# A change to a kernel

A Trainium2 kernel in raw Bass. Each change is traced through the code before it is run; then its result is given, and at the end why.

## The inputs

From the reference program:

~~~python
kernel_name = 'mk_sandwich_d2_jaxref_r8_17b099'
~~~

The reference program's inputs, by name, type and shape:

~~~text
L0_attn_x: float32 [16, 512, 128]
L0_attn_Wq: float32 [128, 128]
L0_attn_bq: float32 [128]
L0_attn_Wkd: float32 [128, 64]
L0_attn_bkd: float32 [64]
L0_attn_Wku: float32 [32, 256]
L0_attn_bku: float32 [256]
L0_attn_Wo: float32 [128, 128]
L0_attn_bo: float32 [128]
L0_ffn_g1: float32 [128]
L0_ffn_be1: float32 [128]
L0_ffn_mix_w: float32 [128, 128]
L0_ffn_mix_b: float32 [128]
L0_ffn_g2: float32 [128]
L0_ffn_be2: float32 [128]
L0_ffn_router_w: float32 [128, 8]
L0_ffn_w1: float32 [8, 128, 512]
L0_ffn_b1: float32 [8, 512]
L0_ffn_w2: float32 [8, 512, 128]
L0_ffn_b2: float32 [8, 128]
L1_attn_Wq: float32 [128, 128]
L1_attn_Wk: float32 [128, 128]
L1_attn_Wv: float32 [128, 128]
L1_attn_Wo: float32 [128, 128]
L1_ffn_gate_w: float32 [14, 128]
L1_ffn_w1: float32 [14, 128, 256]
L1_ffn_b1: float32 [14, 256]
L1_ffn_w2: float32 [14, 256, 128]
L1_ffn_b2: float32 [14, 128]
~~~

## The kernel

This version passes the check below. Parts that the changes do not touch are left out, as marked.

~~~python
from contextlib import ExitStack
import concourse.bass as bass
from concourse import mybir
F32 = mybir.dt.float32
BF16 = mybir.dt.bfloat16
I32 = mybir.dt.int32
U32 = mybir.dt.uint32
ALU = mybir.AluOpType
ACT = mybir.ActivationFunctionType
AX = mybir.AxisListType.X
P = 128
B, T, C = 16, 512, 128
H, D = 16, 8
TT = T // P
# ... lines 15 to 17 left out
NB = 3
# ... lines 19 to 21 left out
SLOTS = TT * (H // 4)
GROUPS = 2 * SLOTS
MAX_GROUPS = [(qt, h0, n) for qt, n in ((0, 4), (1, 2), (2, 1), (3, 1)) for h0 in range(0, 8, n)]
MG = len(MAX_GROUPS)
MAX_PER_SLOT = [3, 3, 3, 3, 3, 3, 2, 2]
NEG = -1e30
LOADS = 16 * 4
WRITES = 16 * 3
def has(b):
    return not isinstance(b, int) or 0 <= b < B
def begun(count):
    return not isinstance(count, int) or count > 0
class Attention:
    def __init__(self, stack, ctx, nc, x_sb):
        def sb(name, shape, dt=F32):
            return stack.enter_context(nc.sbuf_tensor(name, shape, dt))
        def sem(name):
            return ctx.enter_context(nc.semaphore(name))
        self.x = x_sb
        self.q_stack = sb("q_stack", [P, NB, PAIRS, T], BF16)
        self.k_stack = sb("k_stack", [P, NB, 2, PAIRS, T], BF16)
        self.v_aug = sb("v_aug", [P, NB, TT, H, 32])
        self.probs = sb("probs", [P, 4, 2, T])
        self.xn = sb("xn", [P, TT, C])
        self.xn_t = sb("xn_t", [P, T])
        self.gelu = sb("gelu", [64, T])
        self.part = sb("part", [P, 2, 3, T], BF16)
        self.full = sb("full", [P, 2, T])
        self.rest = sb("rest", [P, T])
# ... lines 51 to 53 left out
        self.max_t = sb("max_t", [24, 2, T], BF16)
        self.quad = sb("quad", [P, T])
        self.recip = sb("recip", [P, TT, 4])
        self.heads_out = sb("heads_out", [P, TT, H, D])
        self.heads_t = sb("heads_t", [P, T])
        self.y = sb("y", [P, TT, C])
        self.stats = sb("stats", [P, 2, TT, 6])
        self.mean_var = sb("mean_var", [P, 2, TT, 2])
# ... lines 62 to 68 stand in the diff
            "gelu_full gelu_ready q_full q_ready k_full k_ready".split())
        (self.first_ready, self.rest_ready, self.mid_ready, self.parts_ready, self.v_full, self.v_ready,
         self.parts_written) = (sem(name) for name in
            "first_ready rest_ready mid_ready parts_ready v_full v_ready parts_written".split())
        (self.stack_loaded, self.max_full, self.max_taken, self.max_step, self.max_parts,
         self.maxt_full) = (sem(name) for name in
            "stack_loaded max_full max_taken max_step max_parts maxt_full".split())
        (self.maxt_ready, self.max_written, self.max_loaded, self.scores_full, self.probs_ready,
         self.pv_done) = (sem(name) for name in
            "maxt_ready max_written max_loaded scores_full probs_ready pv_done".split())
        (self.quad_ready, self.outt_full, self.out_recip, self.out_ready, self.headst_full,
         self.headst_ready) = (sem(name) for name in
# ... lines 81 to 88 stand in the diff
    for n in MAX_PER_SLOT * 2:
        out.append(order[:n])
        order = order[n:]
    assert not order
    return out
def sweep(eng, body, first):
    lo, hi = 4, B - 3
    for n in range(first, lo):
# ... lines 97 to 100 left out
    for n in range(hi, B + 3):
        body(n, n % NB)
def attention_tensor(pe, nc, A, W, R, Q=None):
    mm, tr = nc.tensor.matmul, nc.tensor.transpose
    layer = R.layer
    first = layer * B
    schedule = max_schedule()
    misc16 = W.misc[:, :].bitcast(BF16)
    def body(n, turn):
        now = n + first
        cur, nxt, new = turn, (turn + 1) % NB, (turn + 2) % NB
# ... lines 112 to 120 left out
        def scores(slot, half_of_quad):
            j, kt = divmod(slot, TT)
            pair, g = 2 * j + half_of_quad, 2 * slot + half_of_quad
            if slot == 0 and half_of_quad == 0:
                pe.wait_ge(A.max_loaded, 64 * now + 32)
            if slot == SLOTS // 2 and half_of_quad == 0:
                pe.wait_ge(A.max_loaded, 64 * now + 64)
            if begun(GROUPS * now + g - 1):
# ... lines 129 to 139 stand in the diff
            if kt == 0:
                if begun(TT * at + j):
# ... lines 142 to 148 stand in the diff
                              A.v_aug[:, buf, kt, 4 * j + c, :],
                              A.probs[:, g % 4, half, 0:T - kt * P],
                              start=(kt == 0), stop=(kt == TT - 1))
                last.then_inc(A.pv_done, 1)
        def max_group(ph, g):
# ... lines 154 to 160 left out
            bank = W.m_ps[:, g % 2, 0:heads * keys].rearrange("p (h k) -> p h k", h=heads)
            mm(bank[:, :, keys - P:keys], W.ident16[:, :],
               W.causal[:, :].unsqueeze(1).to_broadcast([P, heads, P]), start=True, stop=False,
               skip_group_check=True)
            for h in range(h0, h0 + heads):
                half, pair = h // 4, 4 * ph + h % 4
                last = mm(bank[:, h - h0, :], A.q_stack[:, nxt, pair, qt * P:(qt + 1) * P],
                          A.k_stack[:, nxt, half, pair, 0:keys], start=False,
                          stop=(h == h0 + heads - 1), skip_group_check=True)
            last.then_inc(A.max_full, 1)
        def max_turned(ph, at):
            misc_is_free()
            pe.wait_ge(A.max_parts, 2 * at + ph + 1)
# ... lines 174 to 178 left out
        def heads_turned(j, at):
            misc_is_free()
            pe.wait_ge(A.quad_ready, TT * at + j + 1)
# ... lines 182 to 192 left out
        def project_latent():
            misc_is_free()
            pe.wait_ge(A.xnt_ready, now + 3)
            mm(W.misc[0:64, :], W.wkd[:, :], A.xn_t[:, :], start=True, stop=True).then_inc(A.gelu_full, 1)
            return A.gelu_ready, now + 3
        def project_q():
            misc_is_free()
            pe.wait_ge(A.xnt_ready, now + 3)
            mm(W.misc[:, :], W.wq[layer][:, :], A.xn_t[:, :], start=True, stop=True).then_inc(A.q_full, 1)
# ... lines 202 to 237 left out
        for slot in range(SLOTS):
# ... lines 239 to 260 left out
            if slot > 0 and has(n):
                weigh(slot - 1, now, cur)
# ... lines 263 to 279 left out
            if slot == 7 and has(n - 3):
                misc_is_free()
                free = route_ranks(pe, nc, R, W, n - 3)
            if slot == 8 and has(n - 1):
                free = finish_y()
# ... lines 285 to 291 stand in the diff
                misc_is_free()
                free = route_turn_rows(pe, nc, R, W, n - 2, nxt)
            if slot == 13 and has(n - 2):
                misc_is_free()
                free = route_logits(pe, nc, R, W, n - 2)
    sweep(pe, body, -2 if layer == 0 else -3)
def attention_scalar(act, nc, A, W, R, Q=None):
    do = nc.scalar.activation
    layer = R.layer
    first = layer * B
    def body(n, turn):
        now = n + first
        def exps(slot, i):
            kt, g = slot % TT, 2 * slot + i
            act.wait_ge(A.scores_full, GROUPS * now + g + 1)
            if begun(GROUPS * now + g - 3):
                act.wait_ge(A.pv_done, GROUPS * now + g - 3)
            do(A.probs[:, g % 4, :, 0:T - kt * P], W.s_ps[:, 2 * (g % 2):2 * (g % 2) + 2, 0:T - kt * P],
               ACT.Exp, scale=SCALE).then_inc(A.probs_ready, 1)
        def take_quad(j, at):
            act.wait_ge(A.pv_done, GROUPS * at + 8 * (j + 1))
            if begun(TT * at + j):
                act.wait_ge(A.outt_full, TT * at + j)
            do(A.quad[:, :], W.o_ps[:, :], ACT.Copy).then_inc(A.quad_ready, 1)
        def take_turned_max(ph, at):
            act.wait_ge(A.maxt_full, 2 * at + ph + 1)
            if begun(16 * (2 * (at - 1) + ph + 1)):
                act.wait_ge(A.max_written, 16 * (2 * (at - 1) + ph + 1))
            do(A.max_t[:, ph, :], W.misc[0:24, 0:T // 2].bitcast(BF16), ACT.Copy).then_inc(A.maxt_ready, 1)
# ... lines 321 to 334 left out
        for slot in range(SLOTS):
# ... lines 336 to 339 left out
            if slot == 9 and has(n - 1) and layer == 1:
                act.wait_ge(A.y_full, now)
                if begun(now - 1):
                    act.wait_ge(A.x_ready, now - 1)
                do(A.y[:, :, :].rearrange("p t c -> p (t c)"), W.misc[:, :], ACT.Copy).then_inc(A.y_ready, 1)
            if slot == 12 and has(n + 2):
                act.wait_ge(A.v_full, now + 3)
                if begun(GROUPS * now):
                    act.wait_ge(A.pv_done, GROUPS * now)
# ... lines 349 to 372 left out
            if slot == 2 and has(n - 2):
                act.wait_ge(A.x_ready, n - 1 + layer * B)
                act.sem_inc(W.passed, 1)
# ... lines 376 to 396 left out
def attention_vector(dve, nc, A, W, R, Q=None):
    v = nc.vector
    layer = R.layer
    first = layer * B
    schedule = max_schedule()
    def body(n, turn):
        now = n + first
        cur, nxt, new = turn, (turn + 1) % NB, (turn + 2) % NB
# ... lines 405 to 413 left out
        def split_max(ph):
            src, part, rest = A.neg_max[:, ph, :, :], A.max_part[:, ph], A.max_rest[:, :, :]
# ... lines 416 to 421 left out
            v.tensor_tensor(rest, src, part[:, :, 0, :], ALU.subtract).then_inc(A.max_step, 1)
            dve.wait_ge(A.max_step, steps + 2)
            v.tensor_copy(part[:, :, 1, :], rest).then_inc(A.max_step, 1)
            dve.wait_ge(A.max_step, steps + 3)
            v.tensor_tensor(part[:, :, 2, :], rest, part[:, :, 1, :], ALU.subtract).then_inc(A.max_parts, 1)
        def take_heads(j, at):
            quad = W.misc[:, :].rearrange("p (t h c) -> p t h c", t=TT, h=4)
            dve.wait_ge(A.outt_full, TT * at + j + 1)
            if j == 0:
                if begun(at):
                    dve.wait_ge(A.headst_full, at)
            v.reciprocal(A.recip[:, :, :], quad[:, :, :, D]).then_inc(A.out_recip, 1)
            dve.wait_ge(A.out_recip, TT * at + j + 1)
            v.tensor_tensor(A.heads_out[:, :, 4 * j:4 * j + 4, :], quad[:, :, :, 0:D],
                            A.recip[:, :, :].unsqueeze(3).to_broadcast([P, TT, 4, D]),
                            ALU.mult).then_inc(A.out_ready, 1)
        def mean_var(src, k, stats_sem, var_sem, count):
# ... lines 439 to 442 left out
            dve.sem_inc(W.passed, 1)
# ... lines 444 to 451 left out
        def add_attention():
# ... lines 453 to 455 left out
            last.then_inc(A.x_ready, 1)
        def x_in(t):
            return A.x[:, (n + 2) * TT + t, :]
        for slot in range(SLOTS):
# ... lines 460 to 470 left out
            if slot == 0 and has(n + 2) and layer == 0:
                W.wait_for_x(dve, layer, n + 2)
                if begun(now + 2):
                    dve.wait_ge(A.xn_rstd, now + 2)
                    dve.sem_inc(W.passed, 1)
                mean_var(x_in, 0, A.xn_stats, A.xn_var, now + 3)
                dve.wait_ge(A.xn_var, now + 3)
                v.tensor_scalar(A.minus_mean[:, bass.ds((n + 2) * TT, TT)], A.mean_var[:, 0, :, 0], -1.0, None,
                                ALU.mult).then_inc(A.mean_kept, 1)
            if slot == 1 and has(n + 2):
                dve.wait_ge(A.xn_rstd, now + 3)
                if layer == 0:
                    dve.wait_ge(A.mean_kept, n + 3)
# ... lines 484 to 486 left out
            if slot in (6, 8) and has(n + 2):
                which = 0 if slot == 6 else 1
                dve.wait_ge(A.rest_ready, 2 * (now + 2) + which + 1)
                v.tensor_copy(A.part[:, which, 1, :], A.rest[:, :]).then_inc(A.mid_ready, 1)
# ... lines 491 to 502 left out
            if slot == 1 and isinstance(n, int) and n == -2:
                v.memset(A.k_stack[64:P, :, 0, :, :].bitcast(F32), 0.0)
                v.memset(A.k_stack[0:64, :, 1, :, :].bitcast(F32), 0.0).then_inc(A.rows_set, 1)
            if slot == 3 and has(n - 2):
                route.x_norm(n - 2, nxt)
            if slot == 5 and has(n - 3):
                route.choose(n - 3)
            if slot == 7 and has(n - 3):
                route.place(n - 3, cur)
# ... lines 512 to 515 left out
                collect_sum(dve, nc, Q, W, n + 3, parts=((slot - 11) // 2,))
            if slot == 15 and has(n + 3) and layer == 1:
                collect_add(dve, nc, Q, A, n + 3)
    route = RouteVector(dve, nc, R, A, W)
    v.memset(R.seen[:, :], 0.0).then_inc(R.seen_ready, 1)
    sweep(dve, body, -2 if layer == 0 else -3)
def attention_gpsimd(pool, nc, A, W, R, Q=None):
    g_ = nc.gpsimd
    layer = R.layer
    first = layer * B
    def body(n, turn):
        now = n + first
        cur, nxt = turn, (turn + 1) % NB
        def rstd(k, var_sem, rstd_sem, count, step_sem):
            pool.wait_ge(var_sem, count)
            pool.sem_inc(W.passed, 1)
            if k == 0 and layer == 0:
                g_.tensor_scalar(A.rstd[:, k, :], A.mean_var[:, k, :, 1], EPS, None, ALU.add).then_inc(step_sem, 1)
            else:
                g_.tensor_scalar(A.rstd[:, k, :], A.square_sum[:, k, :], 1.0 / C, EPS, ALU.mult,
                                 ALU.add).then_inc(step_sem, 1)
            pool.wait_ge(step_sem, count)
            g_.tensor_tensor(A.rstd[:, k, :], A.rstd[:, k, :], W.minus_half[:, 0:TT], ALU.pow).then_inc(rstd_sem, 1)
        def first_part(which, ready):
            pool.wait_ge(ready, now + 3)
            if begun(now + 2):
                pool.wait_ge(A.parts_written, 2 * WRITES * (now + 2))
                pool.sem_inc(W.passed, 1)
            g_.tensor_copy(A.part[:, which, 0, :], A.full[:, which, :]).then_inc(A.first_ready, 1)
        def rest(which):
            pool.wait_ge(A.first_ready, 2 * (now + 2) + which + 1)
            if begun(2 * (now + 2) + which):
                pool.wait_ge(A.parts_ready, 2 * (now + 2) + which)
            g_.tensor_tensor(A.rest[:, :], A.full[:, which, :], A.part[:, which, 0, :],
                             ALU.subtract).then_inc(A.rest_ready, 1)
        def last_part(which):
# ... lines 552 to 566 stand in the diff
                    pool.wait_ge(A.x_ready, now - 1)
                    pool.sem_inc(W.passed, 1)
                rstd(1, A.y_var, A.y_rstd, now, A.y_eps)
            if slot == 4 and has(n - 2) and layer == 0:
# ... lines 571 to 592 stand in the diff
def attention_sync(sp, nc, A, W, R, Q, X):
    layer = R.layer
    first = layer * B
    wide = PAIRS * T
    def body(n, turn):
        now = n + first
        cur, nxt, new = turn, (turn + 1) % NB, (turn + 2) % NB
        def maxima(ph, at, buf):
            sp.wait_ge(A.maxt_ready, 2 * at + ph + 1)
            sp.sem_inc(W.passed, 1)
            if begun(32 * (2 * at + ph)):
                sp.wait_ge(A.max_loaded, 32 * (2 * at + ph))
                sp.sem_inc(W.passed, 1)
            sp.dma_start(W.max_dram[ph], A.max_t[:, ph, :]).then_inc(A.max_written, 16)
            sp.wait_ge(A.max_written, 16 * (2 * at + ph + 1))
            sp.sem_inc(W.passed, 1)
            for half in range(2):
                sp.dma_start(
                    A.q_stack[64 * half + MAX_ROW:64 * half + MAX_ROW + 3, buf, 4 * ph:4 * ph + 4, :],
                    W.max_dram[ph].rearrange("(s h p) t -> h s p t", s=3, h=2)[half],
                ).then_inc(A.max_loaded, 16)
        def write_parts(which):
            sp.wait_ge(A.parts_ready, 2 * (now + 2) + which + 1)
            sp.sem_inc(W.passed, 1)
# ... lines 617 to 625 left out
        if isinstance(n, int) and n == B + 1:
            sp.wait_ge(A.scores_full, GROUPS * (first + B))
# ... lines 628 to 632 left out
        if has(n - 2):
            b, src = n - 2, R.total[:, :, :] if layer == 0 else R.rows[:, nxt, :, 0:C]
            if layer == 1:
                sp.wait_ge(R.rows_ready, b + 1)
                sp.sem_inc(W.passed, 1)
                sp.dma_start(W.kept[b].rearrange("(t p) c -> p t c", p=P), src).then_inc(R.kept_written, 16)
        if has(n + 2) and begun(LOADS * (now + 2)):
            sp.wait_ge(A.stack_loaded, LOADS * (now + 2))
            sp.sem_inc(W.passed, 1)
        if has(n + 2):
            write_parts(0)
        if has(n - 2) and layer == 0:
            sp.wait_ge(R.sum_ready, b + 1)
            sp.sem_inc(W.passed, 1)
# ... lines 647 to 651 left out
        if has(n + 2):
            sp.wait_ge(A.parts_written, 2 * WRITES * (now + 3))
            sp.sem_inc(W.passed, 1)
            if begun(GROUPS * now):
                sp.wait_ge(A.scores_full, GROUPS * now)
                sp.sem_inc(W.passed, 1)
            if isinstance(n, int) and n == -2:
                sp.wait_ge(A.rows_set, layer + 1)
            for half in range(2):
                rows = slice(64 * half, 64 * half + 64)
                sp.dma_start(A.q_stack[rows, new, :, :], W.stack_dram[0, :, half]).then_inc(A.stack_loaded, 16)
                sp.dma_start(A.k_stack[rows, new, half, :, :], W.stack_dram[1, :, half]).then_inc(A.stack_loaded, 16)
    spare = W.sorted_in[R.n * REGION:R.n * REGION + R.n * P, :].rearrange("(e p) c -> p e c", p=P)
    sp.dma_start(spare[:, :, 0:C], spread(W.zeros[:, :], 1, [P, R.n, C])).then_inc(R.zeroed, 16)
    sp.dma_start(spare[:, :, C:ROW], W.spare[:, 0:R.n, :]).then_inc(R.zeroed, 16)
    if begun(first):
        sp.wait_ge(A.x_ready, first)
        sp.sem_inc(W.passed, 1)
    sp.dma_start(W.stack_dram[0, ALIBI_ROW:64], W.q_rows).then_inc(A.rows_written, 16)
    sp.dma_start(W.stack_dram[1, ALIBI_ROW:64], W.k_rows[layer]).then_inc(A.rows_written, 16)
    sp.wait_ge(A.rows_written, 32 * (layer + 1))
    sp.sem_inc(W.passed, 1)
# ... lines 674 to 680 left out
class Routing:
    def __init__(self, ctx, nc, bufs, layer, experts, width, table_steps, earlier_loads):
        self.layer, self.n, self.width = layer, experts, width
# ... lines 684 to 688 left out
        def sb(name, shape):
            return ctx.enter_context(nc.sbuf_tensor(f"{name}{layer}", shape, F32))
        def sem(name):
            return ctx.enter_context(nc.semaphore(f"r{layer}_{name}"))
# ... lines 693 to 710 left out
        (self.place_step, self.choice_step, self.var, self.rstd_ready, self.eps_added, self.step, self.rows_ready) = (sem(name) for name in
            "place_step choice_step var rstd_ready eps_added step rows_ready".split())
        (self.ft_full, self.ft_ready, self.logits_full, self.less_ready, self.exp_ready,
         self.chosen_ready) = (sem(name) for name in
            "ft_full ft_ready logits_full less_ready exp_ready chosen_ready".split())
        (self.ranks_full, self.ranks_taken, self.row_ready, self.seen_ready, self.scattered,
         self.kept_written) = (sem(name) for name in
            "ranks_full ranks_taken row_ready seen_ready scattered kept_written".split())
        (self.got_step, self.got_var, self.got_eps, self.got_rstd_ready,
         self.x_collected) = (sem(name) for name in
            "got_step got_var got_eps got_rstd_ready x_collected".split())
        (self.padded, self.zeroed) = (sem(name) for name in
            "padded zeroed".split())
        if layer == 0:
            (self.n_ready, self.gain_step, self.gain_ready, self.total_ready, self.nt_full) = (sem(name) for name in
                "n_ready gain_step gain_ready total_ready nt_full".split())
            (self.nt_ready, self.mix_full, self.sum_ready) = (sem(name) for name in
                "nt_ready mix_full sum_ready".split())
        self.got_loaded = [ctx.enter_context(nc.semaphore(f"r{layer}_got_loaded{i}")) for i in range(layer + 1)]
        self.kept_loaded = [ctx.enter_context(nc.semaphore(f"r{layer}_kept_loaded{i}")) for i in range(layer + 1)]
def table_events(ctx, nc):
    names = "table_step counts_full tiles_ready cum_full marks_ready table_full table_ready pad_ready"
    return {name: ctx.enter_context(nc.semaphore("r_" + name)) for name in names.split()}
def routing_buffers(ctx, nc):
    def sb(name, shape, dt=F32):
        return ctx.enter_context(nc.sbuf_tensor("route_" + name, shape, dt))
# ... lines 737 to 754 left out
def spread(ap, axis, shape):
    return ap.unsqueeze(axis).to_broadcast(shape)
def tiles_mean_var(dve, nc, R, src, stats, mean_var, step_sem, count, var_sem):
# ... lines 758 to 761 left out
    dve.sem_inc(R.passed, 1)
# ... lines 763 to 770 left out
class RouteVector:
    CHOICE_STEPS = (8, 11)
    def __init__(self, dve, nc, R, A, W):
        self.dve, self.nc, self.R, self.A, self.W = dve, nc, R, A, W
    def x_norm(self, b, turn):
        dve, nc, R, A = self.dve, self.nc, self.R, self.A
# ... lines 777 to 788 left out
        dve, nc, R, W = self.dve, self.nc, self.R, self.W
# ... lines 790 to 799 left out
    def logits(self, b):
        dve, nc, R, W = self.dve, self.nc, self.R, self.W
        E = R.n
# ... lines 803 to 809 left out
    def choose(self, b):
        dve, nc, R = self.dve, self.nc, self.R
# ... lines 812 to 819 left out
        v.tensor_tensor(prob, prob, spread(R.sum[:, :], 2, [P, TT, E]), ALU.mult).then_inc(R.choice_step, 1)
        dve.wait_ge(R.choice_step, step + 3)
        dve.sem_inc(R.passed, 1)
# ... lines 823 to 826 left out
        dve.sem_inc(R.passed, 1)
# ... lines 828 to 833 left out
        v.tensor_tensor(R.hot[:, :, :, 0:E],
                        self.W.numbers[:, 0:E].unsqueeze(1).unsqueeze(1).to_broadcast([P, TT, TOP, E]),
                        spread(R.best_f[:, :, :], 3, [P, TT, TOP, E]), ALU.is_equal).then_inc(R.choice_step, 1)
# ... lines 837 to 852 left out
        dve, nc, R, W = self.dve, self.nc, self.R, self.W
# ... lines 854 to 858 left out
    def place(self, b, turn):
        dve, nc, R, W = self.dve, self.nc, self.R, self.W
# ... lines 861 to 863 left out
        v.tensor_tensor(R.hot_rank[:, :, :, 0:E], R.hot[:, :, :, 0:E],
                        spread(R.rank[:, :, 0:E], 2, [P, TT, TOP, E]), ALU.mult).then_inc(R.place_step, 1)
# ... lines 866 to 876 left out
def route_gpsimd_rstd(pool, nc, R, W, b, k):
    g_ = nc.gpsimd
# ... lines 879 to 891 left out
def route_gpsimd_gain(pool, nc, R, W, b):
    g_ = nc.gpsimd
# ... lines 894 to 912 left out
def route_gpsimd_rows(pool, nc, R, W, b, turn):
    pool.wait_ge(R.rstd_ready, 2 * b + 2)
    nc.gpsimd.tensor_tensor(R.rows[:, turn, :, 0:C], R.total[:, :, :], spread(R.rstd[:, 2, :], 2, [P, TT, C]),
                            ALU.mult).then_inc(R.rows_ready, 1)
# ... lines 917 to 935 left out
def route_logits(pe, nc, R, W, b):
    E = R.n
# ... lines 938 to 946 left out
def route_ranks(pe, nc, R, W, b):
    mm, E = nc.tensor.matmul, R.n
# ... lines 949 to 955 left out
    mm(ranks, W.ones16[:, :], spread(R.seen[:, 0:E], 1, [P, TT, E]), start=False, stop=True,
       skip_group_check=True).then_inc(R.ranks_full, 1)
    return R.ranks_taken, b + 1
def route_square_sums(act, nc, R, b, k, src, bias):
    earlier = R.norms * b + k
# ... lines 961 to 984 left out
def scatter(pool, nc, R, W, b, turn, k):
    t, j = divmod(k, TOP)
    if k == 0:
        pool.wait_ge(R.row_ready, b + 1)
        pool.sem_inc(W.passed, 1)
        pool.wait_ge(R.rows_ready, b + 1)
        pool.sem_inc(W.passed, 1)
    pool.indirect_dma_start(W.sorted_in, bass.IndirectOffsetOnAxis(ap=R.row[:, turn, t, j:j + 1], axis=0),
                            R.rows[:, turn, t, :], None).then_inc(R.scattered, 16)
COLLECT_STEPS = 4
def collect_sum(dve, nc, R, W, b, buf=0, use=None, parts=(0, 1)):
# ... lines 996 to 998 left out
    use = b if use is None else use
# ... lines 1000 to 1015 left out
def collect_add(dve, nc, R, A, b, buf=0):
# ... lines 1017 to 1030 left out
def collect_load(sp, R, W, b, buf=0, bufs=1):
# ... lines 1032 to 1037 left out
class Experts:
    def __init__(self, stack, nc, R, events, before):
        F, n = R.width, R.n
        def sb(name, shape, dt=F32):
            return stack.enter_context(nc.sbuf_tensor(f"x{R.layer}_{name}", shape, dt))
# ... lines 1043 to 1057 left out
        self.before = before
def tile_events(ctx, nc):
    def sem(name):
        return ctx.enter_context(nc.semaphore("x_" + name))
    names = "weights_loaded turned_full turned_ready up_full w1_copied hidden_ready down_full out_ready"
    events = {name: sem(name) for name in names.split()}
    events["rows_loaded"] = [sem(f"rows_loaded{i}") for i in range(4)]
    events["copied"] = [sem(f"copied{i}") for i in range(2)]
    events["out_written"] = [sem(f"out_written{i}") for i in range(4)]
# ... lines 1067 to 1087 left out
def experts_tensor(pe, nc, R, X, W):
    mm, tr = nc.tensor.matmul, nc.tensor.transpose
# ... lines 1090 to 1122 left out
def experts_scalar(act, nc, R, X, W):
    func = ACT.Silu if R.layer == 0 else ACT.Gelu
    act.wait_ge(*R.weights_there)
    def body(s, k, i4):
# ... lines 1127 to 1137 left out
        if is_slot(R, s + 4) and k % 2 == 1:
            e = expert_of(act, R, s + 4)
            if begun(c - 3):
                act.wait_ge(X.out_ready, c - 3)
                act.sem_inc(W.passed, 1)
            first = R.width if R.layer == 0 else 0
# ... lines 1144 to 1146 left out
def experts_vector(dve, nc, R, X, W):
# ... lines 1148 to 1150 left out
    def body(s, k, i4):
# ... lines 1152 to 1164 left out
        if is_slot(R, s - 1):
            b = (k - 1) % 4
            dve.wait_ge(X.down_full, c)
            if begun(s - 4):
                dve.wait_ge(X.out_written[b], 4 * X.before + 16 * (i4 + (k - 1) // 4))
                dve.sem_inc(W.passed, 1)
# ... lines 1171 to 1176 left out
def experts_gpsimd(pool, nc, R, X, W):
    pool.wait_ge(*R.weights_there)
    def body(s, k, i4):
        c = s + X.before
        if is_slot(R, s + 3) and R.layer == 0 and k % 2 == 0:
            e = expert_of(pool, R, s + 3)
            if begun(c - 4):
                pool.wait_ge(X.up_full, c - 4)
                pool.sem_inc(W.passed, 1)
            nc.gpsimd.tensor_copy(X.tile[:, (k + 3) % 8, 0:R.width], X.weights[:, bass.ds(e, 1), 0:R.width]
                                  .rearrange("p a f -> p (a f)")).then_inc(X.w1_copied, 1)
        if is_slot(R, s - 1):
            b = (k - 1) % 4
            pool.wait_ge(X.out_ready, c)
            pool.sem_inc(W.passed, 1)
# ... lines 1192 to 1196 left out
def experts_sync(sp, nc, R, X, W):
    def body(s, k, i4):
        c = s + X.before
        if is_slot(R, s + AHEAD):
            row = sp.value_load(R.table[0:1, 1, bass.ds(s + AHEAD, 1)], min_val=0,
                                max_val=R.n * REGION + (R.n - 1) * P)
            if begun(s + AHEAD - 3):
                sp.wait_ge(X.turned_full, c + AHEAD - 3)
                sp.sem_inc(W.passed, 1)
            if begun(s - 2):
                sp.wait_ge(X.out_ready, c - 2)
                sp.sem_inc(W.passed, 1)
# ... lines 1209 to 1211 left out
def table_tensor(pe, nc, R, W):
    mm = nc.tensor.matmul
    E, S = R.n, R.slots
    pe.wait_ge(R.seen_ready, B + 1)
    mm(W.misc[0:E, 0:1], R.seen[:, 0:E], W.ones16[:, 0:1], start=True, stop=True)
    mm(W.misc[:, 8:8 + E], W.ones16[:, :], R.seen[:, 0:E], start=True, stop=True).then_inc(R.counts_full, 1)
    pe.wait_ge(R.tiles_ready, R.layer + 1)
    mm(W.misc[0:E, 64:65], W.upto[0:E, 0:E], R.tiles[0:E, 1:2], start=True, stop=True).then_inc(R.cum_full, 1)
    pe.wait_ge(R.marks_ready, R.layer + 1)
    mm(W.misc[0:1, 128:128 + S], W.ones32[0:E, 0:1], R.marks[0:E, 0:S], start=True, stop=True)
    mm(W.misc[0:1, 320:320 + S], R.tiles[0:E, 1:2], R.marks[0:E, 0:S], start=True, stop=True).then_inc(R.table_full, 1)
def table_vector(dve, nc, R, W):
    v = nc.vector
    E, S = R.n, R.slots
# ... lines 1226 to 1229 left out
    v.tensor_scalar(R.pad_row[:, 0:E], R.rank[:, 0, 0:E], W.partition[:, 0:1], None, ALU.add).then_inc(R.pad_ready, 1)
# ... lines 1231 to 1238 left out
    v.tensor_scalar(R.marks[0:E, 0:S], W.numbers[0:E, 0:S], R.tiles[0:E, 2:3], None, ALU.is_ge).then_inc(R.marks_ready, 1)
    dve.wait_ge(R.table_full, R.layer + 1)
    expert, before = R.table_f[0:1, 0, 0:S], R.table_f[0:1, 1, 0:S]
    v.tensor_copy(expert, W.misc[0:1, 128:128 + S]).then_inc(R.table_step, 1)
    dve.wait_ge(R.table_step, step + 5)
    v.tensor_tensor(before, W.numbers[0:1, 0:S], W.misc[0:1, 320:320 + S], ALU.subtract).then_inc(R.table_step, 1)
    dve.wait_ge(R.table_step, step + 6)
    v.tensor_scalar(before, before, float(P), None, ALU.mult).then_inc(R.table_step, 1)
    dve.wait_ge(R.table_step, step + 7)
    v.scalar_tensor_tensor(before, expert, float(REGION), before, ALU.mult, ALU.add).then_inc(R.table_step, 1)
# ... lines 1249 to 1251 left out
def table_gpsimd(pool, nc, A, R, W):
    pool.wait_ge(A.pv_done, GROUPS * B * (R.layer + 1))
    nc.gpsimd.memset(W.pads[:, 0:R.n, :], 0.0).then_inc(W.pads_set, 1)
    pool.wait_ge(W.pads_set, 2 * R.layer + 1)
    pool.sem_inc(W.passed, 1)
    nc.gpsimd.tensor_scalar(W.pads[:, 0:R.n, C:C + 1], W.numbers[:, 0:R.n].unsqueeze(2), 2.0 * P, W.token_first[:, 1:2],
                            ALU.mult, ALU.add).then_inc(W.pads_set, 1)
# ... lines 1259 to 1261 left out
        pool.indirect_dma_start(W.sorted_in, bass.IndirectOffsetOnAxis(ap=R.pad_row[:, e:e + 1], axis=0),
                                W.pads[:, e, :], None).then_inc(R.padded, 16)
def table_wait(eng, R, loads=False):
    eng.wait_ge(R.table_ready, R.layer + 1)
    if loads:
        eng.wait_ge(R.scattered, MOVES * B)
# ... lines 1268 to 1289 left out
def fold_tensor(pe, nc, W):
    mm = nc.tensor.matmul
# ... lines 1292 to 1294 left out
    mm(W.s_ps[:, 0, 2 * C:2 * C + 8], column(4), W.router[0][:, :], start=True, stop=True,
       skip_group_check=True).then_inc(W.fold_full, 1)
def fold_vector(dve, nc, W):
# ... lines 1298 to 1306 left out
    v.tensor_scalar(W.mix[:, :], W.mix[:, :], W.columns[:, 2:3], None, ALU.mult).then_inc(W.fold_step, 1)
    v.tensor_scalar(W.router[0][:, :], W.router[0][:, :], W.columns[:, 3:4], None, ALU.mult).then_inc(W.fold_step, 1)
# ... lines 1309 to 1314 left out
    v.tensor_scalar(W.row_means[:, :], W.row_means[:, :], 1.0 / C, None, ALU.mult).then_inc(W.fold_step, 1)
# ... lines 1316 to 1319 left out
def number_experts(dve, nc, R, X, W):
    dve.wait_ge(X.weights_loaded, R.weights_loads)
    nc.vector.tensor_copy(X.weights[:, :, X.number], W.numbers[:, 0:R.n]).then_inc(W.experts_numbered, 1)
def fold_experts_tensor(pe, nc, R, X, W):
    pe.wait_ge(X.weights_loaded, R.weights_loads)
    for e in range(R.n):
        for f in range(R.chunks):
            last = nc.tensor.matmul(W.s_ps[:, 0, e * R.chunks + f:e * R.chunks + f + 1], X.w1[:, e, f * P:(f + 1) * P],
                                    W.columns[:, 4:5], start=True, stop=True, skip_group_check=True)
    last.then_inc(W.experts_full, 1)
def fold_experts_vector(dve, nc, R, X, W):
    dve.wait_ge(W.experts_full, 1)
    bias = X.tail[:, :, R.chunks * C:R.chunks * (C + 1)]
    nc.vector.tensor_tensor(bias, bias, W.s_ps[:, 0, 0:R.n * R.chunks].rearrange("p (e f) -> p e f", f=R.chunks),
                            ALU.add)
    nc.vector.tensor_scalar(X.w1[:, :, :], X.w1[:, :, :], W.columns[:, 3:4], None,
# ... lines 1336 to 1351 stand in the diff
            return ctx.enter_context(nc.semaphore(name))
        class W:
            pass
        loads = []
        def sb(stack, name, shape, dt=F32):
            return stack.enter_context(nc.sbuf_tensor(name + "_sb", shape, dt))
        def constant(name, ap, rows=None):
            if rows is not None:
                ap = ap.partition_broadcast(rows)
            tile = sb(ctx, name, list(ap.shape), ap.dtype)
            loads.append((tile, ap))
            return tile
        x_sb = sb(ctx, "x", [P, TILES, C])
        (W.ident, W.ident16, W.causal, W.before, W.ones16, W.ones32) = (constant(name, consts[name]) for name in
# ... lines 1366 to 1371 stand in the diff
        W.wo = [constant(f"wo{i}", weights[f"wo{i}"]) for i in range(2)]
        W.router = [constant(f"router{i}", weights[f"router{i}"]) for i in range(2)]
        (W.wkd, W.wku, W.wk1, W.wv1, W.bq, W.bk) = (constant(name, weights[name]) for name in
            "wkd wku wk1 wv1 bq bk".split())
        (W.bkd, W.mix) = (constant(name, weights[name]) for name in
            "bkd mix".split())
        (W.bo, W.be1, W.mix_b) = (constant(name, weights[name], P) for name in
            "bo be1 mix_b".split())
        W.columns, W.row_means, W.router_bias = sb(ctx, "columns", [P, 5]), sb(ctx, "row_means", [P, 5]), sb(ctx, "router_bias", [1, 8])
        for k, name in enumerate("bv be1 g1 g2 be2".split()):
            loads.append((W.columns[:, k:k + 1], weights[name].unsqueeze(1)))
        W.q_rows, W.k_rows = consts["q_rows"], consts["k_rows"]
        W.experts = weights["experts"]
        def dram(name, shape, dt=F32):
            return nc.dram_tensor(name, shape, dt, kind="Internal").ap()
        W.stack_dram = dram("stack_dram", [2, 64, 2, PAIRS, T], BF16)
        W.max_dram = dram("max_dram", [2, 24, T], BF16)
        W.kept = dram("kept_dram", [B, T, C])
        W.sorted_in = dram("sorted_in", [MAX_E * (REGION + P), ROW])
        W.token_out = dram("token_out", [TOP * B * T + 4 * MAX_E * P, C])
        W.s_ps = ctx.enter_context(nc.psum_tensor("s_ps", [P, 4, T], F32))
        W.m_ps = ctx.enter_context(nc.psum_tensor("m_ps", [P, 2, T], F32))
        W.o_ps = ctx.enter_context(nc.psum_tensor("o_ps", [P, T], F32))
        W.misc = ctx.enter_context(nc.psum_tensor("misc", [P, T], F32))
        constants_loaded, x_first, x_rest, stored = (sem(s) for s in ("constants_loaded", "x_first", "x_rest", "stored"))
        W.passed, W.token_set, W.pads_set = sem("passed"), sem("token_set"), sem("pads_set")
        W.fold_full, W.fold_step, W.folded = (sem(s) for s in
            ("fold_full", "fold_step", "folded"))
        W.experts_full, W.experts_folded, W.experts_numbered = sem("experts_full"), sem("experts_folded"), sem("experts_numbered")
# ... lines 1401 to 1405 left out
        R = []
        for layer in range(2):
# ... lines 1408 to 1414 left out
        for layer in range(2):
# ... lines 1416 to 1421 left out
        def wait_for_x(eng, layer, b):
            if layer == 1:
                eng.wait_ge(R[0].x_collected, b + 1)
                eng.sem_inc(W.passed, 1)
# ... lines 1426 to 1429 left out
        W.wait_for_x = wait_for_x
        x_view = x.rearrange("b (t p) c -> p (b t) c", p=P)
        out_view = out.rearrange("b (t p) c -> p (b t) c", p=P)
        block = ctx.enter_context(nc.Block())
        @block.sync
        def _(sp):
            for b in range(2):
                sp.dma_start(x_sb[:, b * TT:(b + 1) * TT, :], x_view[:, b * TT:(b + 1) * TT, :]).then_inc(x_first, 16)
            for tile, ap in loads[0::2]:
# ... lines 1439 to 1445 stand in the diff
                experts_sync(sp, nc, R[layer], X[layer], W)
                experts_done(sp, R[layer], X[layer])
            def body(b, k, i):
                if has(b + 1):
                    collect_load(sp, R[1], W, b + 1, (k + 1) % 2, 2)
                if has(b - 1):
                    sp.wait_ge(R[1].x_collected, b)
                    sp.sem_inc(W.passed, 1)
# ... lines 1454 to 1457 left out
            sp.wait_ge(stored, 16 * B)
# ... lines 1459 to 1500 left out
                    collect_sum(dve, nc, R[1], W, b, k % 2, i + k // 2)
                    collect_add(dve, nc, R[1], A, b, k % 2)
            final_sweep(dve, body)
        @block.gpsimd
# ... lines 1505 to 1510 stand in the diff
                table_wait(pool, R[layer])
                experts_gpsimd(pool, nc, R[layer], X[layer], W)
            def body(b, k, i):
                if has(b):
# ... lines 1515 to 1524 left out
def shape_constants(np, bf16):
    at = np.arange(P)
    q_rows = np.zeros((16, 2, PAIRS, T))
    q_rows[0:3] = 1
    k_rows = np.zeros((2, 16, 2, PAIRS, T))
# ... lines 1530 to 1532 left out
    for half in range(2):
        bias = slopes[half::2][:, None] * np.arange(T)[None, :] / SCALE
# ... lines 1535 to 1539 left out
    return dict(
        ident=np.eye(P, dtype=f), ident16=np.eye(P).astype(bf16),
        causal=np.where(at[None, :] > at[:, None], NEG, 0.0).astype(bf16),
        before=(at[:, None] < at[None, :]).astype(bf16), ones16=np.ones((P, P)).astype(bf16),
        ones32=np.ones((P, 2), f), zeros=np.zeros((P, C), f),
        upto=(np.arange(MAX_E)[:, None] <= np.arange(MAX_E)[None, :]).astype(f),
        partition=at[:, None].astype(f), numbers=np.tile(np.arange(slots, dtype=f), (P, 1)),
# ... lines 1547 to 1584 left out
~~~

## The check

Each version is built for the chip and then run in the instruction-level simulator with its race detector on. The run must end, and the outputs must be finite and agree with the reference within bounds. A version can fail by a data race, a semaphore race, a deadlock, NaN or inf, wrong values, a read of memory that it has not written, or a refusal by the build. The simulator fills memory that was never written with NaN and refuses most reads of bytes that still belong to an earlier tile.

## Change 1, to the kernel above

~~~diff
--- before.py
+++ after.py
@@ -62,7 +62,7 @@
         self.rstd = sb("rstd", [P, 2, TT])
         self.minus_mean = sb("minus_mean", [P, TILES])
         self.square_sum = sb("square_sum", [P, 2, TT])
-        self.mean_kept = sem("mean_kept")
+        self.mean_kept, self.probs_masked = sem("mean_kept"), sem("probs_masked")
         (self.xn_stats, self.xn_var, self.xn_rstd, self.xn_ready, self.xnt_full, self.xnt_ready) = (sem(name) for name in
             "xn_stats xn_var xn_rstd xn_ready xnt_full xnt_ready".split())
         (self.gelu_full, self.gelu_ready, self.q_full, self.q_ready, self.k_full, self.k_ready) = (sem(name) for name in
@@ -81,8 +81,8 @@
             "quad_ready outt_full out_recip out_ready headst_full headst_ready".split())
         (self.y_full, self.y_ready, self.y_stats, self.y_var, self.y_rstd, self.y_normed) = (sem(name) for name in
             "y_full y_ready y_stats y_var y_rstd y_normed".split())
-        (self.x_ready, self.xn_eps, self.y_eps, self.v_zeroed, self.v_set, self.rows_set, self.rows_written) = (sem(name) for name in
-            "x_ready xn_eps y_eps v_zeroed v_set rows_set rows_written".split())
+        (self.x_ready, self.xn_eps, self.y_eps, self.v_set, self.rows_set, self.rows_written) = (sem(name) for name in
+            "x_ready xn_eps y_eps v_set rows_set rows_written".split())
 def max_schedule():
     order = [(ph, g) for ph in range(2) for g in range(MG)]
     out = []
@@ -129,11 +129,9 @@
                 pe.wait_ge(A.probs_ready, GROUPS * now + g - 1)
             for half in range(2):
                 bank = W.s_ps[:, 2 * (g % 2) + half, :]
-                mm(bank[:, 0:P], W.causal[:, :], W.ident16[:, :], start=True, stop=False,
-                   skip_group_check=True)
                 last = mm(bank[:, 0:T - kt * P],
                           A.k_stack[:, cur, half, pair, kt * P:(kt + 1) * P],
-                          A.q_stack[:, cur, pair, kt * P:T], start=False, stop=True, skip_group_check=True)
+                          A.q_stack[:, cur, pair, kt * P:T], start=True, stop=True)
             last.then_inc(A.scores_full, 1)
         def weigh(slot, at, buf):
             j, kt = divmod(slot, TT)
@@ -142,7 +140,7 @@
                     pe.wait_ge(A.quad_ready, TT * at + j)
             for i in range(2):
                 g = 2 * slot + i
-                pe.wait_ge(A.probs_ready, GROUPS * at + g + 1)
+                pe.wait_ge(A.probs_masked, GROUPS * at + g + 1)
                 for half in range(2):
                     c = 2 * i + half
                     last = mm(W.o_ps[32 * c:32 * c + 32, kt * P:T],
@@ -285,7 +283,7 @@
             if slot == 9 and has(n + 1):
                 free = max_turned(0, now + 1)
             if slot == 11 and isinstance(n, int) and n == -2:
-                pe.wait_ge(A.v_set, layer + 1)
+                pe.wait_ge(A.v_set, 2 * layer + 2)
             if slot == 11 and has(n + 2):
                 free = project_v()
             if slot == 12 and has(n - 2):
@@ -552,15 +550,36 @@
             pool.wait_ge(A.mid_ready, 2 * (now + 2) + which + 1)
             g_.tensor_tensor(A.part[:, which, 2, :], A.rest[:, :], A.part[:, which, 1, :],
                              ALU.subtract).then_inc(A.parts_ready, 1)
+        def mask_future(slot, i):
+            g = 2 * slot + i
+            pool.wait_ge(A.probs_ready, GROUPS * now + g + 1)
+            pool.sem_inc(W.passed, 1)
+            diagonal = A.probs[:, g % 4, :, 0:P]
+            g_.tensor_tensor(diagonal, diagonal, spread(W.keep[:, :], 1, [P, 2, P]),
+                             ALU.min).then_inc(A.probs_masked, 1)
         for slot in range(SLOTS):
+            if has(n):
+                mask_future(slot, 0)
+            if slot == 9 and has(n + 2):
+                last_part(1)
+            if slot == 11 and has(n - 2) and layer == 0:
+                route_gpsimd_rows(pool, nc, R, W, n - 2, nxt)
+            if slot == 6 and has(n + 2):
+                rest(0)
+            if slot == 8 and has(n + 2):
+                rest(1)
+            if slot >= 8 and has(n - 3):
+                scatter(pool, nc, R, W, n - 3, cur, slot - 8)
+            if has(n):
+                mask_future(slot, 1)
             if slot == 0 and has(n + 2):
                 if begun(now + 2):
                     pool.wait_ge(A.xn_ready, now + 2)
                     pool.sem_inc(W.passed, 1)
                 rstd(0, A.xn_var, A.xn_rstd, now + 3, A.xn_eps)
             if slot == 1 and isinstance(n, int) and n == -2:
-                g_.memset(A.v_aug[:, :, :, :, :], 0.0).then_inc(A.v_zeroed, 1)
-                pool.wait_ge(A.v_zeroed, layer + 1)
+                g_.memset(A.v_aug[:, :, :, :, :], 0.0).then_inc(A.v_set, 1)
+                pool.wait_ge(A.v_set, 2 * layer + 1)
                 g_.memset(A.v_aug[:, :, :, :, D:D + 1], 1.0).then_inc(A.v_set, 1)
             if slot == 10 and has(n - 1):
                 if begun(now - 1):
@@ -571,22 +590,15 @@
                 route_gpsimd_shift(pool, nc, R, W, n - 2)
             if slot == 10 and has(n - 2) and layer == 0:
                 route_gpsimd_rstd(pool, nc, R, W, n - 2, 1)
-                route_gpsimd_rows(pool, nc, R, W, n - 2, nxt)
             if slot == 5 and has(n + 2):
                 first_part(0, A.q_ready)
-                rest(0)
             if slot == 7 and has(n + 2):
                 last_part(0)
                 first_part(1, A.k_ready)
-                rest(1)
-            if slot == 9 and has(n + 2):
-                last_part(1)
             if slot == 2 and has(n - 2):
                 route_gpsimd_rstd(pool, nc, R, W, n - 2, 0)
             if slot == 3 and has(n - 2) and layer == 0:
                 route_gpsimd_gain(pool, nc, R, W, n - 2)
-            if slot >= 8 and has(n - 3):
-                scatter(pool, nc, R, W, n - 3, cur, slot - 8)
             if slot == 13 and has(n + 3) and layer == 1:
                 collect_rstd(pool, nc, Q, W, n + 3)
     sweep(pool, body, -2 if layer == 0 else -3)
@@ -1336,16 +1348,17 @@
                             ALU.mult).then_inc(W.experts_folded, 1)
 def route_rows_vector(dve, nc, W):
     v = nc.vector
+    v.tensor_scalar(W.keep[:, :], W.numbers[:, 0:P], W.partition[:, 0:1], 3e38, ALU.is_ge, ALU.mult).then_inc(W.token_set, 1)
     for k in range(3):
         first = (0, TOP * B * T, TOP * B * T + 2 * MAX_E * P)[k]
         last = v.tensor_scalar(W.token_first[:, k:k + 1], W.partition[:, :], 2.0, float(first), ALU.mult, ALU.add)
     v.memset(W.spare[:, :, :], 0.0)
     v.memset(W.zeros[:, :], 0.0).then_inc(W.token_set, 1)
-    dve.wait_ge(W.token_set, 1)
+    dve.wait_ge(W.token_set, 2)
     numbers = W.numbers[:, 0:MAX_E].unsqueeze(2)
     v.tensor_scalar(W.token[:, :], W.numbers[:, 0:TILES], 2.0 * P, W.token_first[:, 0:1], ALU.mult, ALU.add)
     v.tensor_scalar(W.spare[:, :, 0:1], numbers, 2.0 * P, W.token_first[:, 2:3], ALU.mult, ALU.add).then_inc(W.token_set, 1)
-    dve.wait_ge(W.token_set, 2)
+    dve.wait_ge(W.token_set, 3)
 def sandwich(nc, x, consts, weights, out):
     with ExitStack() as ctx:
         def sem(name):
@@ -1366,6 +1379,7 @@
             "ident ident16 causal before ones16 ones32".split())
         (W.upto, W.partition, W.numbers, W.regions, W.minus_half) = (constant(name, consts[name]) for name in
             "upto partition numbers regions minus_half".split())
+        W.keep = sb(ctx, "keep", [P, P])
         W.zeros, W.spare = sb(ctx, "zeros", [P, C]), sb(ctx, "spare", [P, MAX_E, 2])
         W.token, W.token_first = sb(ctx, "token", [P, TILES]), sb(ctx, "token_first", [P, 3])
         W.wq = [constant(f"wq{i}", weights[f"wq{i}"]) for i in range(2)]
@@ -1439,7 +1453,7 @@
                 sp.dma_start(tile[:], ap).then_inc(constants_loaded, 16)
             sp.dma_start(x_sb[:, 2 * TT:, :], x_view[:, 2 * TT:, :]).then_inc(x_rest, 16)
             sp.wait_ge(*all_loaded)
-            sp.wait_ge(W.token_set, 2)
+            sp.wait_ge(W.token_set, 3)
             for layer in range(2):
                 attention_sync(sp, nc, A, W, R[layer], R[0], X[layer])
                 table_wait(sp, R[layer], True)
@@ -1505,6 +1519,7 @@
         def _(pool):
             pool.wait_ge(*all_loaded)
             pool.wait_ge(W.folded, 1)
+            pool.wait_ge(W.token_set, 1)
             for layer in range(2):
                 attention_gpsimd(pool, nc, A, W, R[layer], R[0])
                 table_gpsimd(pool, nc, A, R[layer], W)
~~~

### Trace

1. The hunks in order.
 - `Attention.__init__`: adds semaphore `probs_masked`, drops `v_zeroed`.
 - `scores`: drops the causal matmul. The score matmul becomes `start=True, stop=True` on `W.s_ps` bank `2*(g%2)+half`.
 - `weigh`: waits on `probs_masked` instead of `probs_ready`.
 - PE slot 11, n == -2: `v_set` target becomes `2*layer+2`.
 - Pool: adds `mask_future` twice per slot on `A.probs[:, g%4, :, 0:P]`. `rest(0)` moves from slot 5 to 6, `rest(1)` from 7 to 8, `route_gpsimd_rows` from 10 to 11. `last_part(1)` and `scatter` move earlier within their slots. The `v_aug` memsets use `v_set` alone.
 - `route_rows_vector`: writes `W.keep`; `token_set` targets rise by one.
 - `sandwich`: allocates `keep` [128,128] F32, SP waits for `token_set` 3, Pool for 1.

2. Orientation of the mask. The old matmul gave out[k,q] = causal[q,k], which is NEG where k > q. The new one is `numbers >= partition` times 3e38, so keep[p,q] is 3e38 where q >= p and 0 elsewhere. Partition is the key and the free index is the query, both starting at `kt * P`. Column 0 of `probs` is query kt*128, so the square lines up for every kt. For kt=3 the width is 128 and the whole row is the diagonal block. `min` with 0 gives exactly 0, because exp is not negative; `min` with 3e38 keeps a probability.

3. Is `W.numbers[:, 0:P]` wide enough? It has `slots` columns, whose definition is left out. `table_vector` reads `W.numbers[0:1, 0:S]`. There are 8 scatters per batch of 512 tokens, each moving 128 rows, so 16 batches give 128 full tiles before expert padding. The table needs at least that many slots, so 128 columns are consistent. The regions 128:128+S and 320:320+S in `misc` also allow S up to 192.

4. The score matmul. `start=True` over `bank[:, 0:T - kt*P]` clears the written bits of the 2 KiB bank and overwrites those columns. `exps` reads exactly `0:T - kt*P`. Both operands are bf16 and the output is at most 512 fp32, one bank. The wait `probs_ready >= GROUPS*now+g-1` frees the bank pair from group g-2, unchanged. No partial sum is lost, as one matmul is the whole group.

5. Reuse of `probs`. For slot 0, g=0 and 1; for slot 5, g=10 and 11; for slot 15, g=30 and 31. Group 10 is written by ACT after `pv_done >= 32*now+7`, meaning groups through 6 are finished. Group 6 had buffer 2, the same as 10. PE issued its reading matmuls after `probs_masked >= 32*now+7`, so Pool's in-place write of group 6 is also finished. Pool touches group 10 after `probs_ready >= 32*now+11`. PE reads the unmasked columns too, ordered through Pool's wait and increment. At the batch border, group 0 of `now` waits for `pv_done` 32*now-3, covering group 28 of the preceding batch.

6. Legality on Pool. Both inputs and the output lie in SBUF, fp32, 128 partitions, shape [128,2,128]. The in-place operand has identical element order, and each Q7 core stays on its own partitions. `keep` is written by DVE first in `route_rows_vector` with an increment; Pool waits `token_set >= 1`. DVE's later zeros memset raises it to 2, and the Trainium skill's PSUM page calls the VectorE queue strict FIFO, so the first count belongs to `keep`. DVE waits 2 where it waited 1, then 3, and SP waits 3; the constants agree.

7. `v_set` counts. Layer 0: zero memset makes 1, Pool waits 1, ones memset makes 2, PE waits 2. Layer 1: 3, wait 3, 4, PE waits 4. ACT writes `v_aug` after `v_full`, which follows PE's `project_v`. No printed line still waits on `v_zeroed`.

8. The moved split. For n=0, layer 0: `first_part(0)` slot 5 raises `first_ready` to 5. `rest(0)` slot 6 waits 5 and `parts_ready` 4, from the previous batch's slot 9. DVE slot 6 waits `rest_ready` 5 and raises `mid_ready` to 5. Pool slot 7 runs `last_part(0)` (`parts_ready` 5) and `first_part(1)` (6). `rest(1)` in slot 8 waits 6 and 5. DVE slot 8 follows, then Pool slot 9 `last_part(1)` waits `mid_ready` 6. Every producer precedes its consumer.

9. Can the masks close a cycle? PE slot s runs `weigh(s-1)` and so needs Pool through `mask_future(s-1,1)`.
 - Before mask (8,1), Pool runs `rest(1)` and `scatter` 0. The latter waits for `row_ready` from DVE slot 7 (`place`), fed by PE slot 7, which needs masks only through slot 6.
 - Before mask (9,1) stands `last_part(1)`, fed by DVE slot 8, fed by `rest(1)` in Pool slot 8. DVE's printed wait there needs no later mask.
 - Before mask (11,0) stands the y `rstd`, fed by `finish_y` in PE slot 8 and ACT slot 9 in layer 1. That ACT work needs masks through 7.
 - `exps(s)` needs `pv_done` of slot s-2 only, run by PE in slot s-1, so two slots of slack remain.
 - `first_part(0)` at slot 5 needs `parts_written` for the preceding body, finished by SP without this body's masks as far as printed.
 Some waits, such as the one behind `collect_rstd` in slot 13 and where `project_k` sits, are left out; they are not guessed at.

10. `route_gpsimd_rows` at slot 11 waits `rstd_ready >= 2*b+2`, raised by Pool's own slot 10. `scatter` of that batch begins in slot 8 of the next body and waits `rows_ready >= b+1`. With three turns, the rows written are `nxt`, while scatter reads `cur`; they differ. The older scatters of that buffer are guarded, if at all, by left-out lines; they come two bodies earlier.

11. Inf on the way. Future scores are now exponentiated unmasked. The key bias is `slopes * arange(T) / SCALE`, with the slopes left out. Query 0 against key 127 adds 127 slopes over its own key; a largest slope near 0.7 would give about 89, around fp32's exp limit of 88.7, so inf may land in `probs`. The next operation there is `min`: min(inf, 0) = 0 and no product inf*0 is formed. `pv` reads only after `probs_masked`. Outputs remain finite. Only a checker that rejects an intermediate inf would object.

12. Space grows by 512 bytes per partition; the total cannot be formed. The semaphore count is unchanged.

13. Weighing. No race, miscount or cycle follows from the printed lines. The residual risks are an inf in `probs` being rejected, then a hidden wait that couples Pool's order to PE. The riskiest access is Pool's in-place write of `probs`, closed by `pe.wait_ge(A.probs_masked, GROUPS * at + g + 1)` and ACT's `pv_done` wait. The forecast is a pass.

Verdict before the run: it passes the check (chance of passing: 70 in 100).

### Result

The version was refused by the build.

~~~text
AssertionError: tensor_tensor on nc.gpsimd: min with in0 dt.float32, in1 dt.float32 and out dt.float32 has no Pool-engine datapath: with a floating-point out the Pool engine runs only pow, or add, subtract and mult on floating-point inputs (neuron-cc: NCC_IBIR766 "the Pool engine only supports pow/add/subtract/mult for float TensorTensor", or NCC_IXCG966 / NCC_IXCG083 when in0 is a 32- or 64-bit integer); use nc.vector.tensor_tensor
  line 604, in attention_gpsimd: sweep(pool, body, -2 if layer == 0 else -3)
  line 97, in sweep: body(n, n % NB)
  line 562, in body: mask_future(slot, 0)
  line 558, in mask_future: g_.tensor_tensor(diagonal, diagonal, spread(W.keep[:, :], 1, [P, 2, P]),
~~~

## Trying a fix

The message refuses `mask_future`'s `g_.tensor_tensor` with `min`: for a float output, Pool's TensorTensor takes only `pow`, `add`, `subtract` and `mult`. All operands are float32. Change 1 added this call, and it falls at the first `mask_future(slot, 0)` traced. No other printed Pool `tensor_tensor` uses `min`. A repair needs an allowed operation that still zeroes future probabilities: `mult` by a 0/1 `keep`. That alone is unsafe, since inf times 0 is NaN. With a likely largest slope of 0.707, key 127 exceeds query 0 by 89.8, past fp32's exp limit of 88.7. The exponent must therefore be lowered first. A bias of -32 in `exps` multiplies numerator and ones-column denominator alike, so `take_heads` cancels it. Masking stays on Pool, with its order and counts unchanged; moving it to DVE would reorder another queue.

~~~diff
--- before.py
+++ after.py
@@ -295,4 +295,5 @@
     sweep(pe, body, -2 if layer == 0 else -3)
 def attention_scalar(act, nc, A, W, R, Q=None):
+    act.wait_ge(W.token_set, 1)
     do = nc.scalar.activation
     layer = R.layer
@@ -306,5 +307,5 @@
                 act.wait_ge(A.pv_done, GROUPS * now + g - 3)
             do(A.probs[:, g % 4, :, 0:T - kt * P], W.s_ps[:, 2 * (g % 2):2 * (g % 2) + 2, 0:T - kt * P],
-               ACT.Exp, scale=SCALE).then_inc(A.probs_ready, 1)
+               ACT.Exp, bias=W.exp_shift[:, :], scale=SCALE).then_inc(A.probs_ready, 1)
         def take_quad(j, at):
             act.wait_ge(A.pv_done, GROUPS * at + 8 * (j + 1))
@@ -557,5 +558,5 @@
             diagonal = A.probs[:, g % 4, :, 0:P]
             g_.tensor_tensor(diagonal, diagonal, spread(W.keep[:, :], 1, [P, 2, P]),
-                             ALU.min).then_inc(A.probs_masked, 1)
+                             ALU.mult).then_inc(A.probs_masked, 1)
         for slot in range(SLOTS):
             if has(n):
@@ -1349,5 +1350,6 @@
 def route_rows_vector(dve, nc, W):
     v = nc.vector
-    v.tensor_scalar(W.keep[:, :], W.numbers[:, 0:P], W.partition[:, 0:1], 3e38, ALU.is_ge, ALU.mult).then_inc(W.token_set, 1)
+    v.memset(W.exp_shift[:, :], -32.0)
+    v.tensor_scalar(W.keep[:, :], W.numbers[:, 0:P], W.partition[:, 0:1], None, ALU.is_ge).then_inc(W.token_set, 1)
     for k in range(3):
         first = (0, TOP * B * T, TOP * B * T + 2 * MAX_E * P)[k]
@@ -1380,5 +1382,5 @@
         (W.upto, W.partition, W.numbers, W.regions, W.minus_half) = (constant(name, consts[name]) for name in
             "upto partition numbers regions minus_half".split())
-        W.keep = sb(ctx, "keep", [P, P])
+        W.keep, W.exp_shift = sb(ctx, "keep", [P, P]), sb(ctx, "exp_shift", [P, 1])
         W.zeros, W.spare = sb(ctx, "zeros", [P, C]), sb(ctx, "spare", [P, MAX_E, 2])
         W.token, W.token_first = sb(ctx, "token", [P, TILES]), sb(ctx, "token_first", [P, 3])
~~~

`mult` is on the allowed list. The largest bias excess becomes about 57.8, leaving some 30 for score differences, so future probabilities stay finite and times 0 give 0. The common factor exp(-32) is harmless in fp32. ACT waits for the count behind both constants, and no semaphore is added. Space for `keep` plus one small column, a hidden wait closing a cycle, and unprinted slopes remain the risks. A pass is more likely than not. Chance of passing: 70 in 100.

The patched version passed the check.

The run confirms that the build takes `mult` on Pool and that the 0/1 mask with the shifted exponent agrees with the reference; it was not run on a chip. The patch cures the fault and keeps the masking on Pool. "The exponent must therefore be lowered first" is too strong: capping the scores before `Exp` would also avoid inf times 0. The 0.707 slope is a guess at left-out lines, and no run tested `mult` without the shift, so whether the shift is needed is not shown. The patch gives up `min`'s tolerance of inf.

## Why change 1 failed

The rule that decides the case comes from the build's message: which operators a Pool `tensor_tensor` can run depends on the dtypes of its output and inputs. `A.probs` and `W.keep` both take the default F32 of `sb`, so the floating-point list applies. The assertion comes while the program is built, before any semaphore order or value matters.

Before the change no Pool operator was involved. PE added `W.causal`, with `NEG` at future keys, to the scores in PSUM, and ACT's `Exp` turned those entries into zeros.

On a chip. The build refuses this version, so no program exists and nothing reaches a chip.

The trace in hindsight. Step 6 went wrong. Headed "Legality on Pool", it checked that "Both inputs and the output lie in SBUF, fp32, 128 partitions", then shape, aliasing and core ownership. It never asked whether Pool can execute `ALU.min` on fp32, and so assumed that any elementwise operator is available there.

The printed code gave a cue. The Pool `tensor_tensor` calls in `rstd`, `rest`, `last_part` and `route_gpsimd_rows` use pow, subtract and mult. That alone does not prove a refusal, but it marks `ALU.min` as the one new operator among the printed calls of that form, which called for a check of its own.

Step 13 inherited the omission: it ranked the in-place write as the riskiest access and closed it with semaphores. The recounts in steps 5, 7 and 8 hold. Step 11 raised the inf as a possibility and relied on `min` to absorb it, so its argument does not carry over to `mult`. No run shows whether an inf arises: the failing version was never executed, and the patched version lowers the exponent first.

To carry over. When elementwise work is put on the Pool engine as a `tensor_tensor`, check the operator together with its dtypes, not only memory and shape: with a floating-point out the message allows only pow, or add, subtract and mult on floating-point inputs.
